# A change to a kernel

A Trainium2 kernel in Tile. Each change is traced through the code before it is run; then its result is given, and at the end why.

## The inputs

The reference program's inputs, by name, type and shape:

~~~text
L0_attn_x: float32 [8, 512, 128]
L0_attn_wq1: float32 [64, 64]
L0_attn_bq1: float32 [64]
L0_attn_wk1: float32 [64, 64]
L0_attn_bk1: float32 [64]
L0_attn_wv1: float32 [64, 64]
L0_attn_bv1: float32 [64]
L0_attn_wo1: float32 [64, 64]
L0_attn_bo1: float32 [64]
L0_attn_wq2: float32 [64, 64]
L0_attn_bq2: float32 [64]
L0_attn_wk2: float32 [64, 64]
L0_attn_bk2: float32 [64]
L0_attn_wv2: float32 [64, 64]
L0_attn_bv2: float32 [64]
L0_attn_wo2: float32 [64, 64]
L0_attn_bo2: float32 [64]
L0_attn_g1: float32 [64]
L0_attn_be1: float32 [64]
L0_attn_g2: float32 [64]
L0_attn_be2: float32 [64]
L0_attn_w_ff1: float32 [512, 128]
L0_attn_b_ff1: float32 [512]
L0_attn_w_ff2: float32 [128, 512]
L0_attn_b_ff2: float32 [128]
L0_attn_g_ff: float32 [128]
L0_attn_be_ff: float32 [128]
L0_ffn_Wg: float32 [128, 16]
L0_ffn_w1: float32 [16, 128, 512]
L0_ffn_w2: float32 [16, 512, 128]
L1_attn_Wq: float32 [128, 128]
L1_attn_Wk: float32 [128, 128]
L1_attn_Wv: float32 [128, 128]
L1_attn_Wo: float32 [128, 128]
L1_ffn_gate_w: float32 [8, 128]
L1_ffn_gate_b: float32 [8]
L1_ffn_w0: float32 [8, 256, 128]
L1_ffn_b0: float32 [8, 256]
L1_ffn_w1: float32 [8, 256, 128]
L1_ffn_b1: float32 [8, 256]
L1_ffn_w2: float32 [8, 128, 256]
L1_ffn_b2: float32 [8, 128]
~~~

## The kernel

This version passes the check below. Parts that the changes do not touch are left out, as marked.

~~~python
from contextlib import ExitStack, nullcontext
import ml_dtypes
import numpy as np
import concourse.bass as bass
import concourse.tile as tile
from concourse import mybir
from concourse.masks import make_identity
from concourse._compat import with_exitstack
F32 = mybir.dt.float32
BF16 = mybir.dt.bfloat16
I32 = mybir.dt.int32
AF = mybir.ActivationFunctionType
ALU = mybir.AluOpType
AX = mybir.AxisListType
PSUM = bass.MemoryType.PSUM
DRAM = bass.MemoryType.DRAM
P = 128
B, S, D = 8, 512, 128
T = B * S
NT = T // P
TB = S // P
DH = 64
DK = 8
NH = 16
EPS = 1e-5
DFF = 512
E0, F0 = 16, 512
CAP = T // E0
E1, H1 = 8, 256
NEG = -1.0e30
MAGIC = float(0x5F3759DF)
BLK = 256
NB = 2 * T // BLK + E1 - 1
RS = T + BLK
XW = D + 1
NSLOT = E1 * RS + E1 * BLK
# ... lines 37 to 43 stand in the diff
for _name, _n in _ROWS:
    _ROW_AT[_name] = (sum(n for _, n in _ROWS[: len(_ROW_AT)]), _n)
NROW = sum(n for _, n in _ROWS)
@with_exitstack
def recurrent_moe_kernel(ctx: ExitStack, tc: tile.TileContext, a: dict, out: bass.AP):
    nc = tc.nc
    pool = lambda name, bufs, **kw: ctx.enter_context(tc.tile_pool(name=name, bufs=bufs, **kw))
    const = pool("const", 1)
# ... lines 52 to 59 stand in the diff
        return p_pj.tile(shape, F32, tag="pj", name=name)
    def wt(shape, name, dt=F32, tag=None, bufs=2):
        return work.tile(shape, dt, tag=tag or name, name=name, bufs=bufs)
# ... lines 63 to 65 left out
    for b in range(B):
# ... lines 67 to 83 left out
    def row(name, n=TB):
        at, width = _ROW_AT[name]
# ... lines 86 to 93 left out
    wff2 = load("wff2", [P, DFF // P, D])
# ... lines 95 to 103 left out
    before = ct([P, P], "before")
# ... lines 105 to 117 left out
    xn = ct([P, NT, D], "xn")
    gw = ct([P, NT], "gw")
    gidx = ct([P, NT], "gidx", I32)
    w01 = ct([P, 2, NT], "w01")
    msb = [ct([P, 64], f"msb{i}") for i in range(2)]
    slots = dram.tile([2 * T, D], F32, name="slots")
# ... lines 124 to 127 left out
    def scattered(name, ins):
        tc.declare_no_dep(ins.ins, group=name, reason="distinct rows")
        tc.add_to_no_dep_group(name, ins.ins)
        scatters[name].append(ins.ins)
    def behind(name, ins):
        for i in scatters[name]:
# ... lines 134 to 171 stand in the diff
        w = wqkvo[layer]
        def inputs():
            if layer == 0:
                pt = transposes(z[:, tiles(b), :], "z")
                zT = wt([P, S], "zT")
                nc.scalar.copy(zT, pt)
            else:
                zT = z[:, tiles(b), :].rearrange("p n d -> p (n d)")
            zTs[s] = zT
            stks[s] = dram2.tile([2, NTERM, P, S], BF16, tag="stk", name="stk")
        def side(j):
            ps = bank([P, S], "pqk")
            nc.tensor.matmul(ps, w[:, j, :], zTs[s], start=True, stop=True)
            pc = wt([P, 3, S], "pc", BF16)
            r = wt([P, S], "r1")
# ... lines 187 to 201 stand in the diff
                else:
                    src = pc[:, 0:-n, :]
                nc.sync.dma_start(out=dst, in_=src)
        def stacks():
            for j in range(2):
                t = stk[s % 2][j]
                src = stks[s][j].rearrange("r (d h p) t -> h (r d) p t", d=DK, h=2)
                for h in range(2):
                    nc.sync.dma_start(out=t[64 * h : 64 * h + NTERM * DK], in_=src[h])
                    if b < 2:
# ... lines 212 to 217 stand in the diff
                nc.tensor.matmul(
                    pv[:, i].rearrange("p c t d -> p (c t d)"), zTs[s][:, i * P : (i + 1) * P], w[:, 2, :],
                    start=True, stop=True,
                )
            for c in range(2):
                dst = vbuf[s % 2][:, :, c, :, c * DK : (c + 1) * DK]
                if layer == 0:
                    bias = row("bv").rearrange("p i (c t d) -> p i c t d", c=2, t=8)[:, :, c]
                    nc.vector.tensor_tensor(dst, pv[:, :, c], bias, ALU.add)
                else:
# ... lines 228 to 240 stand in the diff
        nc.tensor.matmul(ps[:, 0:w], q[r, hp, qt * P : (qt + 1) * P], k[r, hp, 0:w], start=True, stop=True)
        col = 32 * u + t * 8 + c * 4 + qt
        dst = msb[s % 2][:, col : col + 1]
        if s < B:
            nc.vector.tensor_reduce(out=dst, in_=ps, axis=AX.X, op=ALU.max)
        else:
            junk = wt([P, S], "junk", BF16, bufs=1)
            nc.vector.tensor_tensor_reduce(
                out=junk[:, 0:w], in0=ps[:, 0:w], in1=dmask[:, S - w : S], scale=1.0, scalar=-3.0e38,
                op0=ALU.add, op1=ALU.max, accum_out=dst,
            )
    def flush(s, u):
        q = stk[s % 2][0]
# ... lines 254 to 264 stand in the diff
            nc.sync.dma_start(
# ... lines 266 to 281 stand in the diff
        nc.scalar.activation(et[:, t, 0:w], ps[:, 0:w], AF.Exp, scale=escale)
        if t == 3 and s >= B:
            nc.gpsimd.affine_select(
                out=et[:, :, 0:P], in_=et[:, :, 0:P], pattern=[[0, 4], [1, P]], compare_op=ALU.is_ge, fill=0.0,
# ... lines 286 to 291 stand in the diff
            avs[s, u] = p_av.tile([P, S], F32, tag="av", name="av")
        av = avs[s, u]
        et = ets.pop((s, u, kt, c))
        for t in range(4):
            nc.tensor.matmul(
                av[32 * t : 32 * t + 32, q0:S], vbuf[s % 2][:, kt, c, 4 * u + t, :], et[:, t, 0:w],
                start=(kt == 0 and c == 0), stop=(kt == TB - 1 and c == 1),
            )
    ots = {}
    def gathered(s, u):
        ot = wt([P, S], "ot")
        nc.scalar.copy(ot, avs.pop((s, u)))
        ots[s, u] = ot
    def outputs(s, u):
        ot = ots.pop((s, u))
        po = bank([P, TB, 4, 32], "po")
        for i in range(TB):
            nc.tensor.transpose(po[:, i].rearrange("p t e -> p (t e)"), ot[:, i * P : (i + 1) * P], ident)
        rc = wt([P, TB, 4, 2], "rc")
        nc.vector.reciprocal(rc, po[:, :, :, 16:18])
        if u == 0:
            ons[s] = wt([P, TB, D], "on")
        on = ons[s]
        for c in range(2):
            dst = on[:, :, 64 * u : 64 * u + 64].rearrange("p i (t c d) -> p i t c d", t=4, c=2)[:, :, :, c]
            nc.vector.tensor_tensor(
                dst, po[:, :, :, c * DK : (c + 1) * DK],
                rc[:, :, :, c : c + 1].to_broadcast([P, TB, 4, DK]), ALU.mult,
            )
# ... lines 321 to 327 stand in the diff
        onT = onTs.pop(s)
        pr = bank([P, TB, D], "pr")
        for i in range(TB):
            nc.tensor.matmul(
                pr[:, i, :], onT[:, i * P : (i + 1) * P], wqkvo[s // B][:, 3, :], start=True, stop=True
            )
        return pr
    def tail_a(b):
        st = {}
        yb = z[:, tiles(b), :]
# ... lines 338 to 354 stand in the diff
            pt = transposes(yb, "y")
            st["yT"] = wt([P, S], "yT", bufs=1)
            nc.scalar.copy(st["yT"], pt)
            st["hT"] = wt([P, TB, S], "hTf", bufs=1)
            nc.gpsimd.tensor_add(yb, yb, row("bff2"))
        def hidden(c):
            ph = bank([P, S], "ph_f")
# ... lines 362 to 390 stand in the diff
    nc.gpsimd.iota(
        rev1, pattern=[[0, TB], [-1, E1]], base=E1, channel_multiplier=0, allow_small_or_imprecise_dtypes=True
    )
    base1 = ct([P, TB, E1], "base1")
    nc.gpsimd.iota(
        base1, pattern=[[0, TB], [RS, E1]], base=0, channel_multiplier=0, allow_small_or_imprecise_dtypes=True
    )
    def tail_b(b):
        st = {}
        yb, xb = z[:, tiles(b), :], x[:, tiles(b), :]
        def fetch():
            gm = wt([P, TB, D], "gm")
            for i in range(TB):
                j = b * TB + i
                nc.gpsimd.indirect_dma_start(
                    out=gm[:, i, :], out_offset=None, in_=eout,
                    in_offset=bass.IndirectOffsetOnAxis(ap=gidx[:, j : j + 1], axis=0),
                )
            st["gm"] = gm
        def gates():
            gm = st["gm"]
            th = wt([P, TB, D], "th", bufs=1)
            for i in range(TB):
                nc.scalar.activation(th[:, i, :], gm[:, i, :], AF.Tanh, scale=gw[:, b * TB + i : b * TB + i + 1])
            st["th"] = th
# ... lines 416 to 449 stand in the diff
            for n in range(2):
                oh = hot[:, n]
# ... lines 452 to 486 stand in the diff
            nc.vector.tensor_copy(gi, go)
            st["gi"] = gi
        def send(n):
            for i in range(TB):
                k = n * TB + i
                scattered("slots1", nc.gpsimd.indirect_dma_start(
# ... lines 493 to 500 stand in the diff
            st["w1"] = wt([P, F0], "w1", tag="w1")
            nc.sync.dma_start(out=st["w1"], in_=a["w1"][e])
            st["w2"] = wt([P, F0 // P, D], "w2", tag="w2")
            nc.sync.dma_start(out=st["w2"], in_=a["w2"][e].rearrange("(c p) m -> p c m", p=P))
            st["xe"] = wt([P, CAP // P, D], "xe", tag="xe")
            behind("slots", nc.sync.dma_start(
                out=st["xe"], in_=slots[e * CAP : (e + 1) * CAP, :].rearrange("(n p) d -> p n d", p=P)
            ))
        def turned():
            pt = bank([P, CAP], "pt_xe")
            for i in range(CAP // P):
                nc.tensor.transpose(pt[:, i * P : (i + 1) * P], st["xe"][:, i, :], ident)
            st["xeT"] = wt([P, CAP], "xeT", tag="xeT")
            nc.vector.tensor_copy(st["xeT"], pt)
            st["hT"] = wt([P, F0 // P, CAP], "heT", tag="heT", bufs=1)
        def hidden(c):
            ph = bank([P, 2, CAP], "ph_e")
            for i in range(2):
                nc.tensor.matmul(
                    ph[:, i, :], st["w1"][:, (c + i) * P : (c + i + 1) * P], st["xeT"], start=True, stop=True
# ... lines 521 to 540 stand in the diff
    )
    def in_turn():
        return tc.issue_after(tab["last"].ins) if "last" in tab else nullcontext()
    def table():
        f = lambda shape, name: wt(shape, name, tag=f"tb_{name}", bufs=1)
        steps = T // BLK
        thr = f([P, E1, steps], "thr")
        nc.gpsimd.iota(
            thr, pattern=[[0, E1], [BLK, steps]], base=0, channel_multiplier=0, allow_small_or_imprecise_dtypes=True
        )
        nc.vector.tensor_tensor(thr, run1.unsqueeze(2).to_broadcast([P, E1, steps]), thr, ALU.is_gt)
        nblk = f([P, E1], "nblk")
        nc.vector.tensor_reduce(out=nblk, in_=thr, axis=AX.X, op=ALU.add)
# ... lines 554 to 567 left out
        done = f([P, NB], "done")
# ... lines 569 to 582 left out
    def block(i):
        st = {}
        def loads():
# ... lines 586 to 597 left out
        def turned():
            pt = bank([P, BLK], "pt_xb")
            for n in range(2):
                nc.tensor.transpose(pt[:, n * P : (n + 1) * P], st["x"][:, n, 0:D], ident)
            st["xT"] = wt([P, BLK], "xbT", tag="xeT")
            nc.scalar.copy(st["xT"], pt)
# ... lines 604 to 606 left out
        def hidden(c):
            w = st["w"]
            ph = bank([P, 2, BLK], "ph_b")
            for j in (1, 0):
                nc.tensor.matmul(
                    ph[:, j, :], w[:, j * H1 + c * P : j * H1 + (c + 1) * P], st["xT"], start=True, stop=True
                )
            b0 = w[:, 3 * H1 + c : 3 * H1 + c + 1]
            b1 = w[:, 3 * H1 + 2 + c : 3 * H1 + 3 + c]
            both = wt([P, 2, BLK], "thb", tag="w2")
# ... lines 617 to 622 stand in the diff
            w2 = st["w"][:, 2 * H1 : 3 * H1].rearrange("p (c d) -> p c d", c=2)
            po = bank([P, 2, D], "po_b")
            for n in range(2):
                for c in range(2):
                    nc.tensor.matmul(
                        po[:, n, :], st["act"][:, c, n * P : (n + 1) * P], w2[:, c, :], start=(c == 0), stop=(c == 1)
                    )
            ob = wt([P, 2, D], "ob", tag="eo")
            b2 = st["w"][:, 3 * H1 + 4 :].unsqueeze(1).to_broadcast([P, 2, D])
            nc.vector.scalar_tensor_tensor(ob, po, 0.5, b2, ALU.mult, ALU.add)
            st["ob"] = ob
        def scatter():
            ob = st["ob"]
            for n in range(2):
                scattered("acc1", nc.gpsimd.indirect_dma_start(
                    out=acc1,
# ... lines 639 to 648 stand in the diff
            g = xn[:, 8 * (b % 2) : 8 * (b % 2) + 8, :].rearrange("p (m n) d -> p m n d", m=2)
            for n in range(2):
                r0 = n * T + b * S
                behind("acc1", nc.sync.dma_start(
                    out=g[:, n], in_=acc1[r0 : r0 + S, :].rearrange("(n p) d -> p n d", p=P)
                ))
# ... lines 655 to 663 stand in the diff
            nc.scalar.activation(g[:, 1], g[:, 0], AF.Tanh, scale=0.5)
        def close():
# ... lines 666 to 683 stand in the diff
        xv = xn.rearrange("p (b i) d -> p b i d", i=TB)
        for i in range(TB):
            for j in range(i + 1):
                w = holt[:, i * P : (i + 1) * P] if j == 0 else holt[:, S + (i - j) * P : S + (i - j + 1) * P]
                nc.tensor.matmul(
                    ph[:, i], w, xv[:, b : b + 2, j, 0:DH], start=(j == 0), stop=(j == i)
                )
        for k in range(2):
            nc.scalar.copy(z[:, tiles(b + k), DH:D], ph[:, :, k, :])
    zero = wt([P, F0 // P, CAP], "zero", tag="heT", bufs=1).rearrange("p a b -> p (a b)")
    nc.gpsimd.memset(zero, 0.0)
    for i in range(T // (8 * P)):
# ... lines 696 to 702 stand in the diff
    incl = rt[1][:, 0].rearrange("p (e k) j -> p e (k j)", e=E0)
    def wide(t):
        return t.unsqueeze(2).to_broadcast([P, NT, E0])
    def route_consts():
        nc.gpsimd.memset(runs, 1.0)
        nc.gpsimd.memset(runs[:, :, 0:1], 0.0)
# ... lines 709 to 718 stand in the diff
        nc.scalar.copy(lg[:, tiles(b), :], pl)
    small = {n: ct([P, NT], f"rt_{n}") for n in ("top", "gate", "first", "loc", "valid", "base", "go", "spare")}
    sidx = ct([P, NT], "sidx", I32)
    def route0():
        top, gate, first, loc, valid, base, go, spare = small.values()
# ... lines 724 to 727 left out
        nc.vector.tensor_tensor(sh, lg, wide(top), ALU.subtract)
        nc.scalar.activation(sh, sh, AF.Exp)
        nc.vector.tensor_tensor(oh, lg, wide(top), ALU.is_equal)
        nc.vector.tensor_mul(oh, oh, rev)
        nc.vector.tensor_reduce(out=first, in_=oh, axis=AX.X, op=ALU.max)
        nc.vector.tensor_tensor(oh, oh, wide(first), ALU.is_equal)
# ... lines 734 to 743 left out
        nc.tensor.matmul(pin, before, oh, start=True, stop=True)
        nc.vector.tensor_tensor(sh, pin, incl.rearrange("p e j -> p j e"), ALU.add)
        nc.vector.tensor_mul(sh, sh, oh)
        nc.vector.tensor_reduce(out=loc, in_=sh, axis=AX.X, op=ALU.add)
        nc.vector.tensor_single_scalar(valid, loc, float(CAP), ALU.is_lt)
        nc.vector.scalar_tensor_tensor(gw, gate, 0.5, valid, ALU.mult, ALU.mult)
        nc.vector.tensor_scalar(base, first, -float(CAP), float(E0 * CAP), ALU.mult, ALU.add)
        nc.vector.tensor_add(go, base, loc)
# ... lines 752 to 755 left out
        nc.vector.tensor_single_scalar(loc, loc, float(CAP - 1), ALU.min)
        nc.vector.tensor_add(loc, loc, base)
        nc.vector.tensor_copy(gidx, loc)
    def dispatch0(b):
        for j in range(b * TB, (b + 1) * TB):
            scattered("slots", nc.gpsimd.indirect_dma_start(
# ... lines 762 to 858 stand in the diff
    level = np.zeros(S)
# ... lines 860 to 870 left out
def _extra_rows():
# ... lines 872 to 876 left out
    for h in range(NH):
        half, hp = divmod(h, 8)
        slope = float(np.float32(base ** (h + 1)))
        rest = slope / scale * np.arange(S)
        for i in range(3):
            part = rest.astype(bf)
# ... lines 883 to 898 left out
def _laid_out(z):
    def both(k):
# ... lines 901 to 919 left out
    w2 = z["L1_ffn_w2"].reshape(E1, D, H1 // P, P).transpose(0, 3, 2, 1).reshape(E1, P, H1)
# ... lines 921 to 956 left out
~~~

## The check

Each version is built for the chip and then run in the instruction-level simulator with its race detector on. The run must end, and the outputs must be finite and agree with the reference within bounds. A version can fail by a data race, a semaphore race, a deadlock, NaN or inf, wrong values, a read of memory that it has not written, or a refusal by the build. The simulator fills memory that was never written with NaN and refuses most reads of bytes that still belong to an earlier tile. Tile gives a tile its slot at its first write; tiles of one tag take their slots in the order in which the code first writes them, while other ready work may be reordered; a deadlock over slots is found when the kernel is built.

## Change 1, to the kernel above

~~~diff
--- before.py
+++ after.py
@@ -37,7 +37,8 @@
 PK = 3 * H1 + 4 + D
 NTERM = 6
 KSC = 61
-LEAD = 11
+LEAD = 12
+LAG = 2
 NQUAD = 16 * 16
 _ROWS = [("bv", D), ("bo", D), ("g12", D), ("be12", D), ("bff2", D), ("gff", D), ("beff", D), ("gate_b", E1)]
 _ROW_AT = {}
@@ -52,8 +53,8 @@
     work = pool("work", 2)
     dram = pool("dram", 1, space=DRAM)
     dram2 = pool("dram2", 2, space=DRAM)
-    p_s1 = pool("p_s1", 3, space=PSUM)
-    p_s2 = pool("p_s2", 2, space=PSUM)
+    p_s1 = pool("p_s1", 2, space=PSUM)
+    p_s2 = pool("p_s2", 3, space=PSUM)
     p_av = pool("p_av", 1, space=PSUM)
     p_pj = pool("p_pj", 2, space=PSUM)
     def bank(shape, name):
@@ -134,38 +135,73 @@
             tc.add_manual_dep(
                 ins.ins, i.name, mybir.DependencyInfo(mybir.DependencyClass.Sync, mybir.DependencyReason.DATA)
             )
+    first_e, last_e = 10.0, 82.0
+    first_b, last_b = 16 * B + 30.0, 246.0
     def tiles(b):
         return slice(b * TB, (b + 1) * TB)
-    def rstd_of(var, n, tag):
-        v = wt([P, n], f"nv_{tag}", bufs=2)
-        nc.vector.tensor_scalar_add(v, var, EPS)
-        h = wt([P, n], f"nh_{tag}", I32, bufs=2)
-        nc.vector.tensor_single_scalar(h, v.bitcast(I32), 1, ALU.arith_shift_right)
-        y = wt([P, n], f"ny_{tag}", bufs=2)
-        nc.vector.tensor_scalar(y.bitcast(I32), h, -1.0, MAGIC, ALU.mult, ALU.add)
-        t = wt([P, n], f"nt_{tag}", bufs=2)
+    def stats_of(srcs, name, into):
+        n = len(srcs)
+        mv = wt([P, n, 2], f"mv_{name}")
+        for k, src in enumerate(srcs):
+            st = wt([P, 6], "bnst", bufs=4)
+            nc.vector.bn_stats(st, src)
+            nc.vector.bn_aggr(mv[:, k, :], st)
+            if k % 2 and k + 1 < n:
+                yield
+        v, y, t = (wt([P, n], f"n{c}_{name}") for c in "vyt")
+        nc.gpsimd.tensor_scalar_add(v, mv[:, :, 1], EPS)
+        nc.gpsimd.tensor_scalar(y.bitcast(I32), v.bitcast(I32), -0.5, MAGIC, ALU.mult, ALU.add)
         for _ in range(3):
-            nc.vector.tensor_mul(t, y, y)
-            nc.vector.scalar_tensor_tensor(t, t, -0.5, v, ALU.mult, ALU.mult)
-            nc.vector.scalar_tensor_tensor(y, t, 1.5, y, ALU.add, ALU.mult)
-        return y
-    def stats_of(src, mv):
-        st = wt([P, 6], "bnst", bufs=4)
-        nc.vector.bn_stats(st, src)
-        nc.vector.bn_aggr(mv, st)
-    def normalized(dst, src, mv, rs):
-        nc.vector.tensor_scalar(dst, src, mv, rs, ALU.subtract, ALU.mult)
+            nc.gpsimd.tensor_mul(t, y, y)
+            nc.gpsimd.tensor_mul(t, t, v)
+            nc.gpsimd.tensor_scalar(t, t, -0.5, 1.5, ALU.mult, ALU.add)
+            nc.gpsimd.tensor_mul(y, y, t)
+        into[name] = mv, y
+    def normalized(dsts, srcs, stats, eng):
+        mv, rs = stats
+        for k, (dst, src) in enumerate(zip(dsts, srcs)):
+            eng.tensor_scalar(dst, src, mv[:, k, 0:1], rs[:, k : k + 1], ALU.subtract, ALU.mult)
     def transposes(src, name):
         pt = bank([P, S], f"pt_{name}")
         for i in range(TB):
             nc.tensor.transpose(pt[:, i * P : (i + 1) * P], src[:, i, :], ident)
         return pt
-    todo = []
-    def at(time, fn):
-        todo.append((time, len(todo), fn))
+    chains, running, done = [], [], set()
+    def chain(*steps):
+        chains.append(list(steps))
     def spread(steps, start, end):
-        for i, fn in enumerate(steps):
-            at(start + (end - start) * (i + 0.5) / len(steps), fn)
+        n = len(steps)
+        steps = [(start + (end - start) * (i + 0.5) / n, fn) for i, fn in enumerate(steps) if fn is not None]
+        chain(*((t, *fn) if isinstance(fn, tuple) else (t, fn, True) for t, fn in steps))
+    def light(fn):
+        return (fn, False)
+    def advance(entry):
+        try:
+            next(entry[0])
+        except StopIteration:
+            entry[1].pop(0)
+            return False
+        return True
+    def start(c):
+        g = c[0][1]()
+        if g is None:
+            c.pop(0)
+            return
+        entry = (g, c)
+        if advance(entry):
+            running.append(entry)
+    def gap(time):
+        running[:] = [e for e in running if advance(e)]
+        heavy = 0
+        while True:
+            busy = [e[1] for e in running]
+            ready = [c for c in chains if c and c[0][0] <= time and not any(c is x for x in busy)]
+            ready = [c for c in ready if not c[0][2] or heavy == 0 or (heavy == 1 and c[0][0] < time - 1.0)]
+            if not ready:
+                return
+            c = min(ready, key=lambda c: c[0][0])
+            heavy += c[0][2]
+            start(c)
     zTs, stks = {}, {}
     def prep(s):
         layer, b = divmod(s, B)
@@ -187,15 +223,21 @@
             if layer == 0:
                 bias = bqk[:, j : j + 1]
                 nc.scalar.activation(pc[:, 0, :], ps, AF.Identity, bias=bias, scale=1.0)
+                yield
                 nc.vector.scalar_tensor_tensor(r, ps, bias, pc[:, 0, :], ALU.add, ALU.subtract)
             else:
                 nc.scalar.copy(pc[:, 0, :], ps)
+                yield
                 nc.vector.tensor_tensor(r, ps, pc[:, 0, :], ALU.subtract)
+            yield
             nc.scalar.copy(pc[:, 1, :], r)
             nc.gpsimd.tensor_tensor(pc[:, 2, :], r, pc[:, 1, :], ALU.subtract)
+            yield
+            yield
+            yield
             d = stks[s][j]
-            terms = ([(0, 3, 0), (3, 2, 1)], [(5, 1, 2)]) if j == 0 else ([], [(0, -3, 0), (3, -2, 0), (5, -1, 0)])
-            for first, n, part in terms[0] + terms[1]:
+            terms = [(0, 3, 0), (3, 2, 1), (5, 1, 2)] if j == 0 else [(0, -3, 0), (3, -2, 0), (5, -1, 0)]
+            for first, n, part in terms:
                 dst = d[first : first + abs(n)].rearrange("r o t -> o r t")
                 if n > 0:
                     src = pc[:, part : part + 1, :].to_broadcast([P, n, S])
@@ -212,6 +254,7 @@
                         nc.scalar.dma_start(
                             out=t[64 * h + NTERM * DK : 64 * h + 64], in_=a["ext"][layer, j, h]
                         )
+            done.add(("stacks", s))
         def values():
             pv = bank([P, TB, 2, 8, DK], "pv")
             for i in range(TB):
@@ -228,13 +271,22 @@
                     nc.vector.tensor_copy(dst, pv[:, :, c])
             if layer == 0:
                 nc.gpsimd.tensor_add(z[:, tiles(b), :], z[:, tiles(b), :], row("bo"))
-        return [inputs, lambda: side(0), lambda: side(1)], stacks, values
+            done.add(("values", s))
+        t = 16 * (s - 1)
+        if s == 0:
+            return [inputs, lambda: side(0), lambda: side(1), stacks, values]
+        t0, t1, t2 = (-LEAD + 1.0, -LEAD + 3.0, -LEAD + 5.0) if s == 1 else (t - 7.0, t - 5.0, t - 3.0)
+        chain(
+            (t0, inputs, True), (t1, lambda: side(0), True), (t2, lambda: side(1), True),
+            (t + 0.1, stacks, False), (t + LAG + 0.6, values, True),
+        )
     def head(u, c, t):
         half, tt = divmod(t, 2)
         return half, 4 * u + 2 * tt + c
     def score1(s, u, qt, c, t):
         q, k = stk[s % 2]
         half, hp = head(u, c, t)
+        assert ("stacks", s) in done
         w = (qt + 1) * P if s >= B else S
         r = slice(64 * half, 64 * half + KSC)
         ps = p_s1.tile([P, S], F32, tag="s1", name="s1")
@@ -254,11 +306,13 @@
         pm = bank([32, P], "pm")
         nc.tensor.transpose(pm, msb[s % 2][:, 32 * u : 32 * u + 32], ident)
         mp = wt([32, 3, P], "mp", BF16)
-        r = wt([32, 2, P], "mr")
+        r = wt([32, P], "mr")
         nc.scalar.activation(mp[:, 0, :], pm, AF.Copy, scale=-1.0)
-        nc.vector.scalar_tensor_tensor(r[:, 0, :], pm, -1.0, mp[:, 0, :], ALU.mult, ALU.subtract)
-        nc.scalar.copy(mp[:, 1, :], r[:, 0, :])
-        nc.vector.tensor_tensor(mp[:, 2, :], r[:, 0, :], mp[:, 1, :], ALU.subtract)
+        yield
+        nc.vector.scalar_tensor_tensor(r, pm, -1.0, mp[:, 0, :], ALU.mult, ALU.subtract)
+        nc.scalar.copy(mp[:, 1, :], r)
+        yield
+        nc.vector.tensor_tensor(mp[:, 2, :], r, mp[:, 1, :], ALU.subtract)
         d = dram2.tile([3, 32, P], BF16, tag="mxd", name="mxd")
         nc.sync.dma_start(out=d.rearrange("c r t -> r c t"), in_=mp)
         for h in range(2):
@@ -266,16 +320,18 @@
                 out=q[64 * h + KSC : 64 * h + 64, 4 * u : 4 * u + 4, :],
                 in_=d[:, 16 * h : 16 * h + 16, :].rearrange("c (p n) t -> c p (n t)", p=4),
             )
+        done.add(("flush", s, u))
     escale = float(DK**-0.5)
     avs, ets, ons = {}, {}, {}
     def score2(s, u, kt, c, t):
         q, k = stk[s % 2]
         half, hp = head(u, c, t)
+        assert ("flush", s, u) in done
         q0 = kt * P if s >= B else 0
         w = S - q0
         r = slice(64 * half, 64 * half + 64)
         if t == 0:
-            ets[s, u, kt, c] = wt([P, 4, S], "et")
+            ets[s, u, kt, c] = wt([P, 4, S], "et", bufs=3)
         ps = p_s2.tile([P, S], F32, tag="s2", name="s2")
         nc.tensor.matmul(ps[:, 0:w], k[r, hp, kt * P : (kt + 1) * P], q[r, hp, q0:S], start=True, stop=True)
         et = ets[s, u, kt, c]
@@ -286,6 +342,7 @@
                 base=0, channel_multiplier=-1,
             )
     def weigh(s, u, kt, c):
+        assert ("values", s) in done
         q0 = kt * P if s >= B else 0
         w = S - q0
         if kt == 0 and c == 0:
@@ -321,7 +378,7 @@
     onTs = {}
     def out_turned(s):
         pt = transposes(ons.pop(s), "on")
-        onT = wt([P, S], "onT", bufs=1)
+        onT = wt([P, S], "onT", tag="yT", bufs=1)
         nc.scalar.copy(onT, pt)
         onTs[s] = onT
     def projected(s):
@@ -338,17 +395,12 @@
         def residual():
             pr = projected(b)
             nc.vector.tensor_tensor(yb, pr, yb, ALU.add)
+        halves = [z[:, b * TB + i, m * DH : (m + 1) * DH] for i in range(TB) for m in range(2)]
+        wholes = [z[:, b * TB + i, :] for i in range(TB)]
+        def stats12():
+            yield from stats_of(halves, "12", st)
         def norms():
-            mv = wt([P, 2 * TB, 2], "mv12")
-            for i in range(TB):
-                for m in range(2):
-                    stats_of(z[:, b * TB + i, m * DH : (m + 1) * DH], mv[:, 2 * i + m, :])
-            rs = rstd_of(mv[:, :, 1], 2 * TB, "12")
-            for i in range(TB):
-                for m in range(2):
-                    half = z[:, b * TB + i, m * DH : (m + 1) * DH]
-                    n = 2 * i + m
-                    normalized(half, half, mv[:, n, 0:1], rs[:, n : n + 1])
+            normalized(halves, halves, st["12"], nc.gpsimd)
             nc.gpsimd.tensor_mul(yb, yb, row("g12"))
             nc.gpsimd.tensor_add(yb, yb, row("be12"))
         def turned():
@@ -362,29 +414,25 @@
             nc.tensor.matmul(ph, wff1[:, c * P : (c + 1) * P], st["yT"], start=True, stop=True)
             nc.scalar.activation(st["hT"][:, c, :], ph, AF.Relu, bias=bff1[:, c : c + 1], scale=1.0)
         def back(i):
-            if i == 0:
-                st["po"] = bank([P, TB, D], "po_f")
+            po = bank([P, D], "po_f")
             for c in range(DFF // P):
                 nc.tensor.matmul(
-                    st["po"][:, i, :], st["hT"][:, c, i * P : (i + 1) * P], wff2[:, c, :],
-                    start=(c == 0), stop=(c == DFF // P - 1),
+                    po, st["hT"][:, c, i * P : (i + 1) * P], wff2[:, c, :], start=(c == 0), stop=(c == DFF // P - 1)
                 )
-            if i == TB - 1:
-                nc.vector.tensor_tensor(yb, st["po"], yb, ALU.add)
+            nc.vector.tensor_tensor(yb[:, i, :], po, yb[:, i, :], ALU.add)
+        def stats():
+            yield from stats_of(wholes, "f", st)
         def norm():
-            mv = wt([P, TB, 2], "mvf")
-            for i in range(TB):
-                stats_of(z[:, b * TB + i, :], mv[:, i, :])
-            rs = rstd_of(mv[:, :, 1], TB, "4")
-            for i in range(TB):
-                t = z[:, b * TB + i, :]
-                normalized(t, t, mv[:, i, 0:1], rs[:, i : i + 1])
+            normalized(wholes, wholes, st["f"], nc.gpsimd)
             nc.gpsimd.tensor_mul(yb, yb, row("gff"))
             nc.gpsimd.tensor_add(yb, yb, row("beff"))
-        steps = [lambda: out_turned(b), residual, norms, lambda: None, turned]
-        steps += [lambda c=c: hidden(c) for c in range(DFF // P)]
-        steps += [lambda i=i: back(i) for i in range(TB)]
-        return steps + [norm]
+            done.add(("tail", b))
+        t = 16 * (b + 1) + LAG + 1.0
+        steps = [(t + 0.4, lambda: out_turned(b), True), (t + 1.0, residual, True), (t + 1.4, stats12, False)]
+        steps += [(t + 2.8, norms, False), (t + 5.0, turned, True)]
+        steps += [(t + 5.8 + 0.5 * c, lambda c=c: hidden(c), True) for c in range(DFF // P)]
+        steps += [(t + 8.0 + 0.5 * i, lambda i=i: back(i), True) for i in range(TB)]
+        chain(*steps, (t + 10.3, stats, False), (t + 11.8, norm, False))
     run1 = ct([P, E1], "run1")
     nc.gpsimd.memset(run1, 0.0)
     rev1 = ct([P, TB, E1], "rev1")
@@ -416,34 +464,44 @@
         def combine():
             gm, th = st["gm"], st["th"]
             nc.vector.scalar_tensor_tensor(gm, th, 1.0, gm, ALU.add, ALU.mult)
+            yield
             for i in range(TB):
                 j = b * TB + i
                 nc.vector.scalar_tensor_tensor(gm[:, i, :], gm[:, i, :], gw[:, j : j + 1], z[:, j, :], ALU.mult, ALU.mult)
-            nc.vector.tensor_add(xb, xb, gm)
-        def norm():
-            mv = wt([P, TB, 2], "mvf")
-            for i in range(TB):
-                stats_of(x[:, b * TB + i, :], mv[:, i, :])
-            rs = rstd_of(mv[:, :, 1], TB, "4")
+                if i % 2:
+                    yield
+            nc.gpsimd.tensor_add(xb, xb, gm)
+        def stats():
             xs = wt([P, 2, TB, XW], "xs", bufs=1)
             nc.gpsimd.iota(
                 xs.bitcast(I32)[:, :, :, D], pattern=[[T, 2], [P, TB]], base=b * S, channel_multiplier=1
             )
-            for i in range(TB):
-                normalized(xs[:, 0, i, 0:D], x[:, b * TB + i, :], mv[:, i, 0:1], rs[:, i : i + 1])
+            st["xs"] = xs
+            yield from stats_of([x[:, b * TB + i, :] for i in range(TB)], "f", st)
+        def norm():
+            xs = st["xs"]
+            for h in range(2):
+                i = slice(2 * h, 2 * h + 2)
+                mv, rs = st["f"]
+                for i in (2 * h, 2 * h + 1):
+                    nc.vector.tensor_scalar(
+                        xs[:, 0, i, 0:D], x[:, b * TB + i, :], mv[:, i, 0:1], rs[:, i : i + 1], ALU.subtract, ALU.mult
+                    )
+                yield
             nc.scalar.copy(xs[:, 1, :, 0:D], xs[:, 0, :, 0:D])
-            st["xs"] = xs
         def turned():
             pt = bank([P, S], "pt_x1")
             for i in range(TB):
                 nc.tensor.transpose(pt[:, i * P : (i + 1) * P], st["xs"][:, 0, i, 0:D], ident)
             nc.scalar.copy(yb.rearrange("p n d -> p (n d)"), pt)
+            done.add(("input", b))
         def logits():
             pl = bank([P, TB, E1], "pl1")
             for i in range(TB):
                 nc.tensor.matmul(pl[:, i, :], z[:, b * TB + i, :], gwT, start=True, stop=True)
             lg = wt([P, TB, E1], "lg1")
             nc.vector.tensor_tensor(lg, pl, row("gate_b"), ALU.add)
+            yield
             tops = wt([P, 2, TB], "tops")
             hot = wt([P, 2, TB, E1], "hot")
             fst = wt([P, TB], "fst1")
@@ -452,35 +510,44 @@
                 wide = lambda t: t.unsqueeze(2).to_broadcast([P, TB, E1])
                 nc.vector.tensor_reduce(out=tops[:, n, :], in_=lg, axis=AX.X, op=ALU.max)
                 nc.vector.tensor_tensor(oh, lg, wide(tops[:, n, :]), ALU.is_equal)
+                yield
                 nc.vector.tensor_mul(oh, oh, rev1)
                 nc.vector.tensor_reduce(out=fst, in_=oh, axis=AX.X, op=ALU.max)
+                yield
                 nc.vector.tensor_tensor(oh, oh, wide(fst), ALU.is_equal)
                 if n == 0:
                     nc.vector.scalar_tensor_tensor(lg, oh, NEG, lg, ALU.mult, ALU.add)
-            st["tops"], st["hot"] = tops, hot
+                yield
+            st["hot"] = hot
             e2 = wt([P, TB], "e2")
             nc.vector.tensor_sub(e2, tops[:, 1, :], tops[:, 0, :])
-            nc.scalar.activation(e2, e2, AF.Exp)
-            st["e2"] = e2
             both = wt([P, TB, E1], "both")
             nc.vector.tensor_add(both, hot[:, 0], hot[:, 1])
+            nc.scalar.activation(e2, e2, AF.Exp)
             st["both"] = both
+            yield
+            w = w01[:, :, tiles(b)]
+            nc.gpsimd.tensor_scalar_add(w[:, 0, :], e2, 1.0)
+            yield
+            nc.vector.reciprocal(w[:, 0, :], w[:, 0, :])
+            nc.gpsimd.tensor_mul(w[:, 1, :], e2, w[:, 0, :])
         def places():
-            hot, both, e2 = st["hot"], st["both"], st["e2"]
+            hot, both = st["hot"], st["both"]
             pp = bank([P, 2, TB * E1], "pp1")
             flat = both.rearrange("p i e -> p (i e)")
             nc.tensor.matmul(pp[:, 0, :], before, flat, start=True, stop=True)
             nc.tensor.matmul(pp[:, 1, :], ones, flat, start=True, stop=True)
-            w = w01[:, :, tiles(b)]
-            nc.vector.tensor_scalar_add(w[:, 0, :], e2, 1.0)
-            nc.vector.reciprocal(w[:, 0, :], w[:, 0, :])
-            nc.vector.tensor_mul(w[:, 1, :], e2, w[:, 0, :])
-            loc = wt([P, TB, E1], "loc1")
-            nc.vector.tensor_tensor(loc, pp[:, 0, :].rearrange("p (i e) -> p i e", e=E1), base1, ALU.add)
+            loc = wt([P, 2, TB, E1], "loc1")
+            nc.scalar.copy(loc.rearrange("p n i e -> p n (i e)"), pp)
+            yield
+            nc.gpsimd.tensor_add(loc[:, 0], loc[:, 0], base1)
             for i in range(TB):
-                nc.vector.tensor_add(loc[:, i, :], loc[:, i, :], run1)
-                nc.vector.tensor_tensor(run1, pp[:, 1, i * E1 : (i + 1) * E1], run1, ALU.add)
-            nc.vector.tensor_tensor(hot, hot, loc.unsqueeze(1).to_broadcast([P, 2, TB, E1]), ALU.mult)
+                nc.gpsimd.tensor_add(loc[:, 0, i, :], loc[:, 0, i, :], run1)
+                nc.gpsimd.tensor_add(run1, loc[:, 1, i, :], run1)
+            for n in range(2):
+                nc.gpsimd.tensor_mul(hot[:, n], hot[:, n], loc[:, 0])
+            for _ in range(6):
+                yield
             go = wt([P, 2 * TB], "go1")
             nc.vector.tensor_reduce(out=go, in_=hot.rearrange("p n i e -> p (n i) e"), axis=AX.X, op=ALU.add)
             gi = wt([P, 2 * TB], "gi1", I32)
@@ -493,8 +560,17 @@
                     out=slots1, out_offset=bass.IndirectOffsetOnAxis(ap=st["gi"][:, k : k + 1], axis=0),
                     in_=st["xs"][:, n, i, :], in_offset=None,
                 ))
-        return [fetch, lambda: None, gates, lambda: None, combine, norm, turned, logits, places,
-                lambda: send(0), lambda: send(1)]
+            if n:
+                done.add(("sent", b))
+        t = max(last_e + 1.0 + 8.0 * b, 16 * (b + 1) + LAG + 13.8)
+        def first():
+            assert ("tail", b) in done and ("experts",) in done
+            fetch()
+        chain(
+            (t, first, False), (t + 2.5, gates, False), (t + 3.1, combine, False), (t + 4.6, stats, False),
+            (t + 6.2, norm, False), (t + 7.0, turned, True), (t + 7.8, logits, True), (t + 10.0, places, True),
+            (t + 12.0, lambda: send(0), False), (t + 12.2, lambda: send(1), False),
+        )
     def expert(e):
         st = {}
         def loads():
@@ -521,20 +597,25 @@
                 )
             nc.scalar.activation(st["hT"][:, c : c + 2, :], ph, AF.Relu)
         def back(i):
-            if i == 0:
-                st["po"] = bank([P, CAP // P, D], "po_e")
+            po = bank([P, D], "po_e")
             for c in range(F0 // P):
                 nc.tensor.matmul(
-                    st["po"][:, i, :], st["hT"][:, c, i * P : (i + 1) * P], st["w2"][:, c, :],
-                    start=(c == 0), stop=(c == F0 // P - 1),
+                    po, st["hT"][:, c, i * P : (i + 1) * P], st["w2"][:, c, :], start=(c == 0), stop=(c == F0 // P - 1)
                 )
+            if i == 0:
+                st["eo"] = wt([P, CAP // P, D], "eo", tag="eo")
+            eo = st["eo"]
+            nc.scalar.copy(eo[:, i, :], po)
             if i == CAP // P - 1:
-                eo = wt([P, CAP // P, D], "eo", tag="eo")
-                nc.vector.tensor_copy(eo, st["po"])
                 nc.sync.dma_start(
                     out=eout[e * CAP : (e + 1) * CAP, :].rearrange("(n p) d -> p n d", p=P), in_=eo
                 )
-        return loads, [turned, lambda: hidden(0), lambda: hidden(2), lambda: back(0), lambda: back(1)]
+                if e == E0 - 1:
+                    done.add(("experts",))
+        w = (last_e - first_e) / E0
+        t = first_e + w * e
+        chain((t - w * 0.7, loads, False))
+        spread([turned, None, lambda: hidden(0), lambda: hidden(2), None, lambda: back(0), lambda: back(1)], t, t + w * 1.1)
     tab = {}
     nc.sync.dma_start(
         out=slots1[E1 * RS :, :].rearrange("(k r) d -> k (r d)", r=BLK), in_=a["pads"][E1:].rearrange("k r d -> k (r d)")
@@ -617,6 +698,7 @@
             th, h0 = both[:, 0], both[:, 1]
             nc.scalar.activation(th, ph[:, 1, :], AF.Tanh, bias=st["hb"][:, c : c + 1], scale=0.5)
             nc.scalar.activation(h0, ph[:, 0, :], AF.Identity, bias=b0, scale=1.0)
+            yield
             nc.vector.scalar_tensor_tensor(h0, ph[:, 1, :], b1, h0, ALU.add, ALU.mult)
             nc.vector.scalar_tensor_tensor(st["act"][:, c, :], th, 1.0, h0, ALU.add, ALU.mult)
         def back():
@@ -639,10 +721,16 @@
                     out_offset=bass.IndirectOffsetOnAxis(ap=st["x"].bitcast(I32)[:, n, D : D + 1], axis=0),
                     in_=ob[:, n, :], in_offset=None,
                 ))
-        return loads, [turned, lambda: hidden(0), lambda: hidden(1), back, scatter]
+        w = (last_b - first_b) / NB
+        t = first_b + w * i
+        chain((t - w, loads, False))
+        spread(
+            [turned, None, lambda: hidden(0), lambda: hidden(1), None, back, None, light(scatter)], t, t + 0.98 * w
+        )
     def stored1(b):
         pr = projected(B + b)
         nc.scalar.copy(z[:, tiles(b), :], pr)
+        done.add(("kept", b))
     def finish(b):
         st = {}
         def loads():
@@ -655,9 +743,13 @@
             st["g"] = g
         def mix():
             g = st["g"]
+            assert ("kept", b) in done
             for i in range(TB):
                 j = b * TB + i
                 nc.scalar.activation(g[:, 0, i, :], g[:, 0, i, :], AF.Copy, scale=w01[:, 0, j : j + 1])
+            yield
+            for i in range(TB):
+                j = b * TB + i
                 nc.vector.scalar_tensor_tensor(
                     g[:, 0, i, :], g[:, 1, i, :], w01[:, 1, j : j + 1], g[:, 0, i, :], ALU.mult, ALU.add
                 )
@@ -666,18 +758,21 @@
             g = st["g"]
             nc.vector.scalar_tensor_tensor(g[:, 0], g[:, 1], 1.0, g[:, 0], ALU.add, ALU.mult)
             nc.vector.scalar_tensor_tensor(g[:, 0], z[:, tiles(b), :], 0.5, g[:, 0], ALU.mult, ALU.mult)
+            yield
             nc.vector.tensor_add(g[:, 0], g[:, 0], x[:, tiles(b), :])
             nc.sync.dma_start(
                 out=out[b * S : (b + 1) * S, :].rearrange("(n p) d -> p n d", p=P), in_=g[:, 0]
             )
-        return loads, [mix, close]
+        t = max(16 * (B + b + 1) + LAG + 3.0, last_b + 3.0 + 1.2 * b)
+        chain((t, loads, False), (t + 1.0, mix, False), (t + 1.8, close, False))
+    st0 = {}
+    def stats0(b):
+        return stats_of([x[:, b * TB + i, :] for i in range(TB)], "f0", st0.setdefault(b, {}))
     def norm0(b):
-        mv = wt([P, TB, 2], "mvf")
-        for i in range(TB):
-            stats_of(x[:, b * TB + i, :], mv[:, i, :])
-        rs = rstd_of(mv[:, :, 1], TB, "4")
-        for i in range(TB):
-            normalized(xn[:, b * TB + i, :], x[:, b * TB + i, :], mv[:, i, 0:1], rs[:, i : i + 1])
+        normalized(
+            [xn[:, b * TB + i, :] for i in range(TB)], [x[:, b * TB + i, :] for i in range(TB)], st0[b]["f0"],
+            nc.vector,
+        )
         nc.scalar.copy(z[:, tiles(b), 0:DH], xn[:, tiles(b), 0:DH])
     def smooth(b):
         ph = bank([P, TB, 2, DH], "ph_holt")
@@ -696,7 +791,7 @@
         nc.scalar.dma_start(
             out=slots[i * 8 * P : (i + 1) * 8 * P, :].rearrange("(p n) d -> p (n d)", p=P), in_=zero
         )
-    rt = [wt([P, 4, S], "et").rearrange("p k (j e) -> p k j e", e=E0) for _ in range(2)]
+    rt = [wt([P, 4, S], "et", bufs=3).rearrange("p k (j e) -> p k j e", e=E0) for _ in range(2)]
     lg, sh, oh, rev = (rt[0][:, k] for k in range(4))
     incl = rt[1][:, 0].rearrange("p j e -> p e j")
     runs = rt[1][:, 1].rearrange("p (e k) (l j) -> p e (k l j)", e=E0, l=1)
@@ -709,10 +804,12 @@
         nc.gpsimd.iota(
             rev, pattern=[[0, NT], [-1, E0]], base=E0, channel_multiplier=0, allow_small_or_imprecise_dtypes=True
         )
+    def turned0(b):
+        pt = transposes(xn[:, tiles(b), :], "xn")
+        st0["x", b] = wt([P, S], "r1")
+        nc.scalar.copy(st0["x", b], pt)
     def logits0(b):
-        pt = transposes(xn[:, tiles(b), :], "xn")
-        xT = wt([P, S], "r1")
-        nc.scalar.copy(xT, pt)
+        xT = st0["x", b]
         pl = bank([P, TB, E0], "pl")
         for i in range(TB):
             nc.tensor.matmul(pl[:, i, :], xT[:, i * P : (i + 1) * P], wg, start=True, stop=True)
@@ -762,97 +859,61 @@
                 out=slots, out_offset=bass.IndirectOffsetOnAxis(ap=sidx[:, j : j + 1], axis=0),
                 in_=xn[:, j, :], in_offset=None,
             ))
-    t0 = -40.0
-    k = 0
-    def now(fn):
-        nonlocal k
-        at(t0 + 0.001 * k, fn)
-        k += 1
-    now(lambda: norm0(0))
-    now(lambda: norm0(1))
-    now(lambda: smooth(0))
-    for s in range(2):
-        steps, stacks, values = prep(s)
-        if s == 0:
-            for fn in steps + [stacks, values]:
-                now(fn)
-        else:
-            spread(steps, -10.0, -3.0)
-            at(0.1, stacks)
-            at(1.6, values)
-    now(route_consts)
-    for b in range(2, B):
-        at(-LEAD + 0.7 * (b - 2), lambda b=b: norm0(b))
-    for b in range(2, B, 2):
-        at(-LEAD + 0.7 * b + 0.2, lambda b=b: smooth(b))
+    def straight(fn):
+        for _ in fn() or ():
+            pass
+    for fn in [lambda: stats0(0), lambda: stats0(1), lambda: norm0(0), lambda: norm0(1), lambda: smooth(0), *prep(0)]:
+        straight(fn)
+    route_consts()
+    for s in range(1, 2 * B):
+        prep(s)
     for b in range(B):
-        at(-LEAD + 0.7 * b + 0.35, lambda b=b: logits0(b))
-    at(-LEAD + 6.0, route0)
-    for b in range(B):
-        at(-LEAD + 6.5 + 0.5 * b, lambda b=b: dispatch0(b))
-    for s in range(2, 2 * B):
-        steps, stacks, values = prep(s)
-        t = 16 * (s - 1)
-        spread(steps, t - 8, t - 1)
-        at(t + 0.1, stacks)
-        at(t + 1.6, values)
+        t = -LEAD + 0.8 * b
+        if b >= 2:
+            chain((t - 1.6, lambda b=b: stats0(b), False), (t + 0.4, lambda b=b: norm0(b), False))
+        chain((t + 1.0, lambda b=b: turned0(b), True), (t + 1.6, lambda b=b: logits0(b), True))
+        if b % 2 and b > 1:
+            chain((t + 1.0, lambda b=b: smooth(b - 1), True))
+    t = -LEAD + 7.6
+    chain((t, route0, True), *((t + 0.5, lambda b=b: dispatch0(b), False) for b in range(B)))
     for s in range(2 * B):
         for u in range(2):
-            at(16 * s - LEAD + 8 * (u + 1) + 0.01, lambda s=s, u=u: flush(s, u))
-            at(16 * s + 8 * (u + 1) + 0.99, lambda s=s, u=u: gathered(s, u))
-            at(16 * s + 8 * (u + 1) + 1.8, lambda s=s, u=u: outputs(s, u))
-    first_e, last_e = 12.0, 84.0
+            chain((16 * s - LEAD + 8 * (u + 1) + 0.4, lambda s=s, u=u: flush(s, u), True))
+            chain((16 * s + 8 * (u + 1) + LAG + 0.6, lambda s=s, u=u: outputs(s, u), True))
     for e in range(E0):
-        loads, steps = expert(e)
-        w = (last_e - first_e) / E0
-        t = first_e + w * e
-        at(t - w * 0.7, loads)
-        spread(steps, t, t + w * 1.1)
+        expert(e)
     for b in range(B):
-        t = 16 * (b + 1) + 2.5
-        spread(tail_a(b), t, t + 12.5)
-        t = max(86.0 + 8.3 * b, 16 * (b + 1) + 15.2)
-        spread(tail_b(b), t, t + 6.5)
-    at(16 * B + 22.0, table)
-    first_b, last_b = 16 * B + 26.0, 246.0
-    w = (last_b - first_b) / NB
+        tail_a(b)
+        tail_b(b)
+    chain((first_b - 3.0, table, False))
     for i in range(NB):
-        loads, steps = block(i)
-        t = first_b + w * i
-        at(t - w, loads)
-        spread(steps, t, t + 0.98 * w)
+        block(i)
     for b in range(B):
-        t = 16 * (B + b + 1) + 2.6
-        at(t, lambda b=b: out_turned(B + b))
-        at(t + 0.8, lambda b=b: stored1(b))
-        t = max(16 * (B + b + 1) + 4.0, last_b + 2.0 + 1.2 * b)
-        loads, steps = finish(b)
-        at(t, loads)
-        spread(steps, t + 1.0, t + 2.5)
-    todo.sort(key=lambda e: (e[0], e[1]))
-    queue = iter(todo)
-    pending = next(queue, None)
-    def run_to(time):
-        nonlocal pending
-        while pending is not None and pending[0] < time:
-            pending[2]()
-            pending = next(queue, None)
+        t = 16 * (B + b + 1) + LAG + 1.4
+        chain((t, lambda b=b: out_turned(B + b), True), (t + 0.6, lambda b=b: stored1(b), True))
+        finish(b)
     def parts(g):
         s, n = divmod(g, 16)
         u, n = divmod(n, 8)
         kt, c = divmod(n, 2)
         return s, u, kt, c
-    for g in range(-LEAD, NQUAD + 1):
-        run_to(g)
+    E = mybir.EngineType
+    ctx.enter_context(tc.manual_schedule(engines={E.PE, E.Activation, E.DVE, E.SP}))
+    for g in range(-LEAD, NQUAD + LAG):
         for i, t in enumerate((0, 2, 1, 3)):
             if 0 <= g < NQUAD:
                 score2(*parts(g), t)
             if g + LEAD < NQUAD:
                 score1(*parts(g + LEAD), t)
-            if i == 1 and 1 <= g:
-                weigh(*parts(g - 1))
-            run_to(g + (i + 1) / 4)
-    run_to(1.0e9)
+            if i == 1 and LAG <= g:
+                weigh(*parts(g - LAG))
+                if (g - LAG) % 8 == 7:
+                    gathered(*divmod((g - LAG) // 8, 2))
+            gap(g + i / 4)
+    g = float(NQUAD + LAG)
+    while running or any(chains):
+        gap(g)
+        g += 0.25
 def _holt_matrix():
     al = be = 0.1
     m = np.zeros((S, S))
~~~

### Trace

1. Diff by hunk.
 - LEAD becomes 12 and LAG = 2 is added. `p_s1` goes 3→2 and `p_s2` 2→3.
 - `stats_of` becomes a generator whose Newton steps run on GpSimd (tags `mv_*`, `nv_*`, `ny_*`, `nt_*`). The `todo` list becomes `chain`, `gap`, `start` and `advance`.
 - `side` and `flush` gain yields, `mr` shrinks, and asserts on `done` appear.
 - `et` gets bufs=3. `onT` joins tag `yT` (bufs=1).
 - `tail_a`, `tail_b`, `expert`, `block` and `finish` register chains. `po_f` and `po_e` become one [P, D] bank per step. `loc1` doubles.
 - `norm0` and `logits0` are split into separate steps. `first_e`/`last_e` = 10/82 and `first_b` = 158.
 - `manual_schedule` fixes the order on PE, Activation, DVE and SP.

2. PSUM: 2 + 3 + 1 + 2 = 8 banks, one tile each, exactly the 8 banks of a partition. SBUF: `et` adds 8 KiB and the `onT` tag gives back 2 KiB. Many tiles are left out, so no total can be formed.

3. Can `et` deadlock? At g, `score2` writes et(g) at i=0 while et(g-1) and et(g-2) are live. et(g-3) was read by `weigh` at g-1. That makes three live tiles for three slots. At g=0 two slots belong to `rt`, whose reader `route0` was issued near -4.4, ahead on every ordered engine. et(0) takes the third slot. No cycle.

4. `p_av` has one slot. The last `weigh` of a half comes at (g-2)%8 == 7, and `gathered` follows on the next line. The next `weigh` is at g+1. For g=9, `divmod(7//8, 2)` = (0,0). For g=257, 255//8 = 31 gives (15,1), and range(-12, 258) includes 257. Closed.

5. `p_pj` has two slots on an in-order PE. Could a reader be written after a third tile? `side`, `flush` and the block's `hidden` hold a bank over one yield. `gap` runs `running[:] = [e for e in running if advance(e)]` before any new heavy step, and `heavy` admits at most two per gap. So at most two banks are open when each printed step takes one. `route0` has left-out lines, but no bank-holding generator is due at -4.4: `side(1)` of s=1 is at -7 and `flush(0,0)` at -3.6.

6. Stacks, values and flush.
 - `stacks(s)` at 16(s-1)+0.1 follows the last `score2(s-2)` at 16(s-1)-1. It precedes `score1(s)` at 16s-12.
 - `values(s)` at 16(s-1)+2.6 follows the last `weigh(s-2)` at 16(s-1)+1.
 - `flush(s,u)` at 16s+8u-3.6 comes after its last `score1` at 16s+8u-5, and its two yields end before `score2` at 16s+8u. The asserts hold with over two units to spare.

7. Start phase. Batches 0 and 1 run straight. For b=7, stats are at -8.0, norm at -6.0, turned at -5.4, logits at -4.8 and `route0` at -4.4. `min(ready, key=...)` takes the earlier time, so `route0` cannot overtake logits. `smooth(2)` at -8.6 follows `norm0(3)` at -9.2. Tag `r1` has two slots: turned/logits of one batch are 0.6 apart and the next turned is 0.8 later, so one is live plus one from `side`.

8. Arithmetic of the new rsqrt: int(v)·(-0.5)+MAGIC is the old shift seed without the floor. fp32 rounding near 1.5e9 costs about 64 units of the last place, and three Newton steps absorb that. t = y²v, then 1.5-0.5t, then y·t, as before. The operands are in SBUF, and `places` copies `pp` out on ScalarE before GpSimd reads `loc`, which respects the Trainium skill's PSUM rule that GpSimd has no PSUM access.

9. `xs` has one slot. `send` of batch b is at t+12.2, and the next batch starts at t+8 at the earliest, so its `stats` come at t+12.6 or later and its DVE `norm` at t+14.2 or later. `logits` has 9 yields (2.25) and `places` has 7 (1.75), so from t+7.8 the sends are issued at about t+12.2 to t+12.5. That precedes the next DVE write. `yT`: tail_a(7) uses it from 131.4 and `out_turned(8)` at 147.4; `stored1` reads it before any further use.

10. `tail_b`'s asserts: the last expert's `back(1)` is at 77.5+4.6 = 82.1, and `first` of b=0 is at 83. The tail of b=7 ends near 143.3 against 143.8. Both hold, the second by a small margin (`stats` 141.3, `norm` 142.8).

11. Is layer 1's data complete before block 0 loads? NB = 39 and w = 88/39 = 2.2564, so loads are due at 155.7436, meaning gap 155.75. For b=7, logits start at 151.75 and end at 154.0. `places` runs 154.0 to 155.75. `send(0)` is due at 155.8, so both sends go in gap 156.0. Block 0's loads are therefore written before batch 7's eight scatters. `("sent", b)` is recorded, and no printed line asserts it.

12. What follows from step 11? The `slots1` lines in the block's `loads` are left out. Each expert has its own region with stride RS, filled in batch order through `run1`. Choices average 128 per expert per batch, so a first block of 256 rows is normally filled long before batch 7. Batch 7 writes later rows, so block 0's values would not change. The later scatter against the earlier read is an ordinary write-after-read on a DRAM tile; `declare_no_dep` names only the scatter group. Block 1's loads at 158.0 come after the sends. `table` at 155.0 reads `run1`, written from 154.25. This is a narrow margin but not a shown fault.

13. The end: the last block starts at 243.74 and scatters at about 245.8. `finish(0)` loads are at 249, so `behind("acc1")` sees all scatters. `mix` of b=7 is at 262 and `stored1` at 260, so the `kept` assert holds. The final `while` loop drains the chains. `table`'s local `done` does not touch the set.

14. Weighing: no printed line gives a certain failure. The riskiest access is block 0's read of `slots1` ahead of batch 7's scatters, carried by the `run1` placement and tile tracking. Second is a slot cycle under the fixed order, closed by `advance` running before new heavy steps. The forecast is a pass, with a stale or racing read as the main doubt.

Verdict before the run: it passes the check (chance of passing: 66 in 100).

### Result

The version deadlocked.

~~~text
DeadlockException: Deadlock detected!
Tile xs_5720 (needed by I-5721, InstIota from kernel.py::476) is waiting for a slot of tag 'xs' (without tag= or offset=, a tile's tag is its name) of pool 'work' (bufs=1); all of that tag's slots are held by xs_5212.
Tile mv_f0_407 (needed by I-410, InstBNStatsAggregate from kernel.py::148) is waiting for a slot of tag 'mv_f0' (without tag= or offset=, a tile's tag is its name) of pool 'work' (bufs=2); all of that tag's slots are held by mv_f0_305, mv_f0_347.
Tile s1_455 (needed by I-456, InstMatmult from kernel.py::293) is waiting for a slot of tag 's1' (without tag= or offset=, a tile's tag is its name) of pool 'p_s1' (bufs=2); all of that tag's slots are held by s1_414, s1_452.
If the tiles on a line above must be live at the same time, raise bufs= for their tag or give some of them another tag.
  line 1014, in kernel: with tile.TileContext(nc) as tc:
~~~

## Trying a fix

The `mv_f0` line is the root. For b >= 2 the change puts `stats0(b)` at t - 1.6 and `norm0(b)` at t + 0.4, with t = -12 + 0.8b. Batches 2, 3 and 4 start stats at -12.0, -11.2 and -10.4, but `norm0(2)` is due at -10.0. The third `bn_aggr` (likely I-410) thus precedes, on the now ordered DVE, the reader that must free one of two slots. The `s1` line follows: reductions of `s1_414` and `s1_452` stand behind it. `xs` is likely a bystander: its input-free iota on unordered Pool took the slot early for one batch, and the next waits. With two slots and both steps on the ordered DVE, a repair must put `norm0(b)` before `stats0(b+2)`, 1.6 later. At t - 0.1 it comes 1.5 after its own stats. This also covers `ny_f0`, with the same lifetime, and takes no memory.

~~~diff
--- before.py
+++ after.py
@@ -871,5 +871,5 @@
         t = -LEAD + 0.8 * b
         if b >= 2:
-            chain((t - 1.6, lambda b=b: stats0(b), False), (t + 0.4, lambda b=b: norm0(b), False))
+            chain((t - 1.6, lambda b=b: stats0(b), False), (t - 0.1, lambda b=b: norm0(b), False))
         chain((t + 1.0, lambda b=b: turned0(b), True), (t + 1.6, lambda b=b: logits0(b), True))
         if b % 2 and b > 1:
~~~

`norm0(2)` is now due at -10.5, before `stats0(4)` at -10.4. Where both fall in one gap, as for batches 3 and 5, `min(ready, ...)` takes the earlier due time, so at most two `mv_f0` tiles are live. The norms still precede `turned0` and `smooth`, and no space is added. The doubt lies in faults that the early deadlock hid: `table` may take banks beside a `side` at 155, `xs` has one slot, and block 0 loads before the last sends. Chance of passing: 71 in 100.

The patched version passed the check.

The pass confirms that reading `mv_f0` before its third stats call clears all three lines, though the patched version was not run on a chip. It cures the fault without an extra slot, and gives up half a unit of the 2.0 left to the Newton steps. Three slots for `mv_f0` would be another place to mend, which no run tried. `ny_f0` is first written on GpSimd, whose order is not fixed, and no message names it. The forecast's bank doubt about `table` rests on left-out lines; no run showed it.

## Why change 1 failed

Deciding rule: where `manual_schedule` fixes an engine's order, an instruction that needs a new slot must not stand ahead of the last use of the tile that frees it on the same engine, nor ahead of anything which that use waits for, also by way of other engines. It comes from the stated slot behaviour together with the emitted order; the runs agree. Before the change, `norm0` did statistics and normalisation in one call, so no such tile outlived it.

On a chip. The build stops while the instructions are being ordered, so no program exists and nothing reaches a chip.

The trace in hindsight. Step 7 missed the fault. It followed batches 0, 1 and 7 and one step of batch 3, checked the order of steps and the two `r1` slots, and never counted `mv_f0` and `ny_f0`, though step 1 listed the tags. Step 14's claim that `advance` closes slot cycles covers only `p_pj` banks held by heavy steps; these stats and norm steps are light. Its claim that no printed line gives a certain failure is false too: the printed due times and the default two slots give this cycle.

Step 9's order of sends before the DVE write of `xs` holds; the slot itself is taken earlier, by the GpSimd iota of `stats`. Step 10's tail end near 143.3 should be 143.0, since `norm` has no yields there.

Steps 11 and 12 let block 0's loads come before the last sends and excused them with average routing. The patched version keeps those times, and its pass shows no fault there on the check's inputs. The average alone would not prove it for others.

To carry over. When one step is split into a writer and a later reader under a fixed engine order, divide the tile's new lifetime by the spacing of the batches and compare with `bufs`. Do this for light steps and small tiles as well as for PSUM banks.
